# A change to a kernel

A Trainium2 kernel in raw Bass. Each change is traced through the code before it is run; then its result is given, and at the end why.

## The inputs

From the reference program:

~~~python
kernel_name = 'mk_lm_tower_d1_tok_ids4096_r4_4f096e'
~~~

The reference program's inputs, by name, type and shape:

~~~text
x: int32 [8, 512]
L0_tok_probs: float32 [8]
L0_tok_E_in: float32 [8, 50257, 32]
L0_tok_W_out: float32 [8, 1024, 32]
L0_attn_in_proj_w: float32 [1024, 4096]
L0_attn_conv_w: float32 [2048, 4]
L0_attn_conv_b: float32 [2048]
L0_attn_x_proj_w: float32 [96, 2048]
L0_attn_dt_proj_w: float32 [2048, 64]
L0_attn_dt_bias: float32 [2048]
L0_attn_A_log: float32 [2048, 16]
L0_attn_D_param: float32 [2048]
L0_attn_out_proj_w: float32 [1024, 2048]
L0_attn_dt_ln_w: float32 [64]
L0_attn_B_ln_w: float32 [16]
L0_attn_C_ln_w: float32 [16]
L0_ffn_W: float32 [1024, 1024]
L0_ffn_b: float32 [1024]
L0_ffn_A: float32 [64, 1024]
L0_ffn_B: float32 [1024, 64]
L0_ffn_gate_w: float32 [4, 1024]
L0_ffn_gate_b: float32 [4]
~~~

## The kernel

This version passes the check below. Parts that the changes do not touch are left out, as marked.

~~~python
from contextlib import ExitStack
import concourse.bass as bass
from concourse import mybir
ALU = mybir.AluOpType
ACT = mybir.ActivationFunctionType
AX = mybir.AxisListType
F32 = mybir.dt.float32
I32 = mybir.dt.int32
P = 128
TB = 4
GT = 4
HB = 2
# ... lines 13 to 18 left out
STEPS = 64
SLOTS = 4 * STEPS
# ... lines 21 to 77 left out
def ge(eng, sem, value):
    if value <= 0:
        return
    eng.wait_ge(sem, value)
class It:
    def __init__(self, b, nb):
        self.b = b
        self.nb = nb
        self.scan = 0 <= b < nb
        self.behind = 1 <= b <= nb
        self.ahead = b < nb - 1
        self.scan_before = 1 <= b <= nb
        self.ahead2 = b + 2 < nb
    def z_tiles(self):
        own = {slot: (self.b, tile) for slot, tile in Z_SLOT.items() if tile >= 4} if self.scan else {}
# ... lines 93 to 95 left out
        if self.ahead:
            own.update({slot: (self.b + 1, tile) for slot, tile in Z_SLOT.items() if tile < 4})
        return own
    def fills(self):
        b, rows = self.b, []
        if self.ahead:
# ... lines 102 to 109 left out
        rows += [(slot, "mx"[dt_in_x(4 * b + g + 1, g, i)], ("D", 4 * b + g + 1, i)) for slot, (g, i) in D_SLOT.items()
                 if (self.scan if g < 3 else self.ahead)]
        return sorted(rows)
    def tiles(self):
        rows = [(slot, "Z", bz, tile) for slot, (bz, tile) in self.z_tiles().items()]
        if self.ahead:
# ... lines 116 to 140 left out
def build(nc, ids, ein, wout, probs_col, w_in, conv_w, conv_b, wx, dtw, dt_bias, a_log, d_par, ln_w,
          w_o, w_f, ag, bt, gate_b, out):
    NB, L, H = out.shape
# ... lines 144 to 146 left out
    N = a_log.shape[2]
# ... lines 148 to 154 left out
    assert GROUPS * N == STEPS and L == TB * P
# ... lines 156 to 160 left out
    b_dram = nc.dram_tensor("b_rows", (NB, 1, N * L), F32, kind="Internal").ap()
# ... lines 162 to 164 left out
    with ExitStack() as ctx:
# ... lines 166 to 195 left out
        b_row = sb("b_row", [P, 4, L])
# ... lines 197 to 249 left out
        b_loaded = [sem(f"b_loaded{j}") for j in range(4)]
# ... lines 251 to 257 left out
        low_stored, out_stored, b_stored, bias_stored, consts, consts_w = (
            sem(n) for n in ("low_stored", "out_stored", "b_stored", "bias_stored", "consts", "consts_w"))
        hT_ready, back_mm, dt_mm, o_step, emb_mm, f_step, l3_mm, fl_mm, rt_mm, f_mm, e1_mm, e2_mm, e3_mm, x_mm, z_mm, xp_mm, bct_mm = (
            sem(n) for n in ("hT_ready", "back_mm", "dt_mm", "o_step", "emb_mm", "f_step", "l3_mm", "fl_mm", "rt_mm", "f_mm",
                             "e1_mm", "e2_mm", "e3_mm", "x_mm", "z_mm", "xp_mm", "bct_mm"))
        wt_mm, g_mm, chunk_mm, sums_mm, ag_mm, ag_done, bias_mm, bias_copied = (
            sem(n) for n in ("wt_mm", "g_mm", "chunk_mm", "sums_mm", "ag_mm", "ag_done", "bias_mm", "bias_copied"))
        m_free, x_free, f_free, p_free = sem("m_free"), sem("x_free"), sem("f_free"), sem("p_free")
        scan_done, stt_done, part_scaled, part_added, gate_done, routed, shifted, bc_done, c_copied, dt_done = (
            sem(n) for n in ("scan_done", "stt_done", "part_scaled", "part_added", "gate_done", "routed", "shifted", "bc_done",
                             "c_copied", "dt_done"))
        var1_done, mv2_done, rms_done, rstd1_done, rstd2_done, rrms_done, root_chain, rrms_chain, rstd1_near, rstd2_near, rrms_near, newton = (
            sem(n) for n in ("var1_done", "mv2_done", "rms_done", "rstd1_done", "rstd2_done", "rrms_done", "root_chain", "rrms_chain", "rstd1_near", "rstd2_near",
                             "rrms_near", "newton"))
        dev_done = sem("dev_done")
        e_chain, l_chain, conv_chain, sh_chain, rt_chain, bc_chain = (
            sem(n) for n in ("e_chain", "l_chain", "conv_chain", "sh_chain", "rt_chain", "bc_chain"))
        setup_v, setup_a, setup_p, wp_chain, wpc_ready, g_ready = (
            sem(n) for n in ("setup_v", "setup_a", "setup_p", "wp_chain", "wpc_ready", "g_ready"))
        exp_done, low_scaled, tap_done, silu_done, zsilu_done, sp_chain, sp_done, exp_scores, sums_copied, wt_evac, st_evac = (
            sem(n) for n in ("exp_done", "low_scaled", "tap_done", "silu_done", "zsilu_done", "sp_chain", "sp_done",
                             "exp_scores", "sums_copied", "wt_evac", "st_evac"))
        mul_done, dtu_done, yg_done = (sem(n) for n in ("mul_done", "dtu_done", "yg_done"))
        NCONST = 11
        before_first = It(-1, NB)
        block = ctx.enter_context(nc.Block())
        def pair_at(ba, q):
            return z_st[:, q % 2, :, :] if ba == 0 and q % 4 >= 2 else cz[:, q % 2, :, :]
        def run(step):
            for b in range(NB + 1):
                for s in range(STEPS):
                    step(It(b, NB), s)
        @block.sync
        def _(sp):
            def load_w(bb, pos, src):
                j, prev = pos % 4, pos - 4
                if prev < 0 and bb == 0:
                    sp.wait_ge(sums_mm, 2)
                elif prev % 24 < 16:
                    ge(sp, o_step, 32 * bb + 16 * (prev // 24) + prev % 24 + 1)
                else:
                    ge(sp, f_step, 16 * bb + 8 * (prev // 24) + prev % 24 - 16 + 1)
                sp.dma_start(w_ring[:, j, :], src).then_inc(w_loaded[j], 16)
            def load_y(bb, tp, half, kp):
                pos = 16 * tp + 8 * half + kp
                j = pos % 4
                ge(sp, o_step, 32 * bb + pos - 3)
                ge(sp, y_stored[kp % 2], 16 * (4 * bb + kp // 2 + 1))
                sp.dma_start(y_ring[:, j, :, :], y_dram[bb:bb + 1, 2 * kp:2 * kp + 2, :, tp * LH:(tp + 1) * LH]
                             .rearrange("o i p t -> p (o i) t")).then_inc(y_loaded[j], 16)
            def load_m(kind, batch, tile):
                place = ring[kind, batch, tile]
                j = place % 4
                if place >= 4:
                    kind_before, batch_before, tile_before = by_place[place - 4]
                    sp.wait_ge(x_mm if kind_before == "X" else z_mm, 16 * batch_before + tile_before + 1)
                if batch == 0 and tile % 4 == 0:
                    for part in (2 * (tile // 4), 2 * (tile // 4) + 1):
                        part += 0 if kind == "X" else 8
                        sp.wait_ge(m_stored[part % 4], 16 * (part // 4 + 1))
                sp.dma_start(m_ring[:, j, :], m_dram[tile if kind == "X" else 16 + tile]).then_inc(m_loaded[j], 16)
            def load_chunk(c, after):
                ge(sp, chunk_mm, after)
                sp.dma_start(chunks[chunk_at[c]][:, :, :], w_in[4 * c:4 * c + 4].rearrange("e p d -> p e d")) \
                    .then_inc(chunk_loaded[chunk_at[c]], 16)
            def load_dtw(gn):
                ge(sp, dt_mm, 4 * gn)
                gi = gn % GROUPS
                sp.dma_start(dtw_sb[0:R, :], dtw[:, gi * L:(gi + 1) * L]).then_inc(dtw_loaded, 16)
                sp.dma_start(dtw_sb[R:R + 1, :], bias_dram[:, gi * L:(gi + 1) * L]).then_inc(dtw_loaded, 16)
            def load_u(gn, gi, bn):
                ge(sp, mul_done, 64 * (gn - 1))
                for q in (2 * gi, 2 * gi + 1):
                    if bn == 0:
                        sp.wait_ge(first_stored[q % 4], 16 * (q // 4 + 1))
                    else:
                        sp.wait_ge(cz_stored[q % 2], 16 * (4 * (bn - 1) + gi + 1))
                sp.nop(nofuse=True)
                sp.dma_start(u_sb[:, gi % 2, :, :], xc_dram[bn:bn + 1, 4 * gi:4 * gi + 4, :, :]
                              .rearrange("o i p t -> p (o i) t")).then_inc(u_loaded[gi % 2], 16)
            def load_szg(b, g, pair):
# ... lines 339 to 344 stand in the diff
                sp.dma_start(idx[:, :], ids[bn]).then_inc(idx_loaded, 16)
            def step(it, s):
                bb = it.b - 1
                z_tiles = it.z_tiles()
                for slot in range(4 * s, 4 * s + 4):
                    if it.behind and slot in O_SLOT and O_SLOT[slot][3] == 0:
                        tp, half, kp, m = O_SLOT[slot]
                        if kp >= 0:
                            load_w(bb, 24 * tp + 8 * half + kp, w_o[8 * half + kp])
                            load_y(bb, tp, half, kp)
                        elif half == 0:
                            ge(sp, emb_mm, 4 * bb + 2 * tp)
                            sp.wait_ge(low_stored, 16 * (bb + 1))
                            sp.dma_start(lowTb[:, :, :, :].rearrange("p b k t -> p (b k t)"),
                                         low_dram[bb, :, tp * L:(tp + 1) * L]).then_inc(lowb_loaded, 16)
                    if it.behind and slot in W_SLOT and W_SLOT[slot][3] == 0:
                        tp, half, k, m = W_SLOT[slot]
                        load_w(bb, 24 * tp + 16 + 4 * half + k, w_f[4 * half + k])
                    if it.ahead and slot in X_SLOT:
                        load_m("X", it.b + 1, X_SLOT[slot])
                    if slot in z_tiles:
                        load_m("Z", *z_tiles[slot])
                    if it.b == 0 and slot in FOLD_SLOT and FOLD_SLOT[slot][1] == 15 and FOLD_SLOT[slot][0] < 7:
                        load_chunk(FOLD_SLOT[slot][0] + 1, 2 * FOLD_SLOT[slot][0] + 2)
                    if it.b == 0 and slot in SUMS_SLOT and SUMS_SLOT[slot][1] == 0:
                        half = SUMS_SLOT[slot][0]
                        if half:
                            sp.wait_ge(sums_mm, 1)
# ... lines 373 to 378 stand in the diff
                    load_idx(it.b + 2)
                if n == 2 and (it.scan if g < 3 else it.ahead):
                    load_dtw(G + 1)
                    if g < 3:
                        load_u(G + 1, g + 1, it.b)
                if n == 8 and g == 3 and it.ahead:
                    load_u(G + 1, 0, it.b + 1)
                if n == 14 and it.scan:
                    for p in range(2):
                        ge(sp, y_stored[p], 16 * G)
                    sp.nop(nofuse=True)
                    sp.dma_start(xcg[:, :, :], xc_dram[it.b:it.b + 1, 4 * g:4 * g + 4, :, :]
                                  .rearrange("o i p t -> p (o i) t")).then_inc(xcg_loaded, 16)
                    ge(sp, yg_done, 4 * G)
                    sp.nop(nofuse=True)
                    load_szg(it.b, g, 0)
                if n == 3 and (it.scan if g else it.scan_before):
                    gp, by = (g - 1) % GROUPS, it.b if g else it.b - 1
                    sp.wait_ge(yg_done, 4 * (G - 1) + 2)
                    sp.nop(nofuse=True)
                    load_szg(by, gp, 1)
            for dst, src in ((wout_sb, wout), (pc_sb, probs_col)):
                sp.dma_start(dst[:], src).then_inc(consts_w, 16)
            load_idx(0)
            for c in range(3):
                load_chunk(c, 0)
            for dst, src in ((a_sb[:], a_log), (cw_sb[:], conv_w), (cb_sb[:], conv_b), (dtb_sb[:], dt_bias), (d_sb[:], d_par),
                             (lnw_sb[:, 0:R], ln_w[:, 0:R]), (lnw_sb[:, R + 1:E + 1], ln_w[:, R:E]), (gb_sb[:], gate_b),
                             (wx_sb[:], wx), (ag_sb[:], ag), (bt_sb[0:LR, :], bt[0:LR, :])):
                sp.dma_start(dst, src).then_inc(consts, 16)
            load_idx(1)
            load_chunk(3, 2)
            for c in range(4):
                load_m("X", 0, c)
            load_chunk(4, 6)
            for c in range(4, 8):
                load_m("X", 0, c)
            sp.wait_ge(bias_stored, 16)
            load_dtw(0)
            for c in range(8, 16):
                load_m("X", 0, c)
            load_u(0, 0, 0)
            run(step)
        @block.gpsimd
        def _(pool):
            nc.gpsimd.memset(zero_sb, 0.0).then_inc(setup_p, 1)
            pool.wait_ge(setup_p, 1)
            nc.gpsimd.affine_select(out=ident[:, :], in_=zero_sb, compare_op=ALU.not_equal, fill=1.0, base=0,
                                    pattern=[[-1, P]], channel_multiplier=1).then_inc(setup_p, 1)
            nc.gpsimd.memset(ones_sb[:, :], 1.0).then_inc(setup_p, 1)
            nc.gpsimd.memset(bcn[:, :, R:R + 1], 1.0).then_inc(setup_p, 1)
            nc.gpsimd.memset(bc_sq[:, :, R:R + 1], 1.0).then_inc(setup_p, 1)
            nc.gpsimd.memset(lnw_sb[:, R:R + 1], 1.0).then_inc(setup_p, 1)
            nc.gpsimd.memset(eps_sb[:, 0:1], EPS_LN).then_inc(setup_p, 1)
            nc.gpsimd.memset(eps_sb[:, 1:2], EPS_RMS).then_inc(setup_p, 1)
            def gather(bb, tb):
                if tb == 0:
                    pool.wait_ge(idx_loaded, 16 * (bb + 1))
                ge(pool, e3_mm, bb)
                pool.nop(nofuse=True)
                nc.gpsimd.indirect_dma_start(
                    out=low[:, tb, :], out_offset=None, in_=ein,
                    in_offset=bass.IndirectOffsetOnAxis(ap=idx[:, tb:tb + 1], axis=0)).then_inc(low_loaded[tb], 16)
            def delta(gn, i):
                p = gn % 2
                pool.wait_ge(dt_done, 4 * gn + i + 1)
                if i == 0:
                    pool.wait_ge(u_loaded[p], 8 * (gn - p) + 16)
                nc.gpsimd.tensor_tensor(u_sb[:, p, i, :], u_sb[:, p, i, :], dt_sb[:, p, i, :], ALU.mult) \
                    .then_inc(dtu_done, 1)
            def add_part(S):
                tb = TB - 1
                if S < 0 or S % 16 in (0, 15):
                    return
                pool.wait_ge(part_scaled, scaled_count(S) + 1)
                if S % 16 > 1:
                    pool.wait_ge(part_added, pool_count(S - 1) + 1)
                nc.gpsimd.tensor_tensor(y_acc[:, tb, :], y_acc[:, tb, :], y_part[:, S % 2, :], ALU.add).then_inc(part_added, 1)
            def add_parts(S):
                if (S - 3) % 16 != 14:
# ... lines 459 to 494 left out
            def step(it, s):
                S, g, n = STEPS * it.b + s, s // 16, s % 16
                G = GROUPS * it.b + g
                if it.behind and not it.scan and s < 2:
                    add_parts(S)
                if it.scan:
                    pool.wait_ge(b_loaded[s % 4], 16 * (16 * it.b + s // 4 + 1))
                    for i in range(GT):
# ... lines 503 to 507 left out
                        nc.gpsimd.tensor_tensor(dBx[:, (4 * S + i) % NX, :], u_sb[:, g % 2, i, :], b_row[:, s % 4, :], ALU.mult) \
                            .then_inc(mul_done, 1)
                for slot in range(4 * s, 4 * s + 4):
                    if it.behind and slot in P_RS:
                        second_root(it.b - 1, P_RS[slot])
                    if it.ahead and slot == P_E2:
                        first_root(it.b + 1)
                    if it.ahead and slot == P_NORM:
                        project_root(it.b + 1)
                if n in (2, 4) and (it.scan if g else it.scan_before):
# ... lines 518 to 523 left out
                if n in (13, 15) and (it.scan if g < 3 else it.ahead):
# ... lines 525 to 538 left out
        def _(pe):
# ... lines 540 to 589 left out
            def states_transposed(it, s, tb):
                S, G = STEPS * it.b + s, GROUPS * it.b + s // 16
# ... lines 592 to 595 left out
                elif tb == 0:
                    pe.wait_ge(stt_done, stt_count(S - 1, 2) + 1)
                elif tb == 1:
# ... lines 599 to 605 left out
            def y_back(it, s, half):
                G = GROUPS * it.b + s // 16
                for i in (2 * half, 2 * half + 1):
                    if i == 0:
                        pe.wait_ge(stt_done, stt_count(STEPS * it.b + s, 0))
                    elif i >= 2:
# ... lines 612 to 759 left out
            def fill(it, slot):
# ... lines 761 to 781 left out
                if it.ahead:
# ... lines 783 to 797 left out
                if slot in D_SLOT:
                    g, i = D_SLOT[slot]
                    if it.scan if g < 3 else it.ahead:
                        dt_raw(GROUPS * it.b + g + 1, g, i)
            def fill_at(it, at):
                if at + LAG < SLOTS:
                    fill(it, at + LAG)
                elif it.b < NB:
                    fill(It(it.b + 1, NB), at + LAG - SLOTS)
            def step(it, s):
                back = s % 16 == 0 and (it.scan if s else it.scan_before)
# ... lines 809 to 813 left out
                for tb in range(TB):
                    if it.scan:
# ... lines 816 to 868 left out
        def _(dve):
# ... lines 870 to 937 left out
            def scores(bb, tp):
# ... lines 939 to 941 left out
                linked(sh_chain, base + 1, nc.vector.tensor_tensor(route[:, 0, :, :], fl_sb[:, :, LR:LC],
                                                                   rstd2[:, :].unsqueeze(2).to_broadcast([P, HB, NR]), ALU.mult))
# ... lines 944 to 946 left out
                nc.vector.tensor_tensor(route[:, 0, :, :], route[:, 0, :, :],
                                        route1[:, 0, :].unsqueeze(2).to_broadcast([P, HB, NR]), ALU.subtract) \
                    .then_inc(shifted, 1)
            def choose(bb, tp):
# ... lines 951 to 960 left out
                then(nc.vector.tensor_tensor(pr, ex, inv.unsqueeze(2).to_broadcast([P, HB, NR]), ALU.mult))
# ... lines 962 to 964 left out
                then(nc.vector.tensor_tensor(ex, pr, top.unsqueeze(2).to_broadcast([P, HB, NR]), ALU.is_lt))
# ... lines 966 to 969 left out
                for r, hi in enumerate((8, 16, 32, 64)):
                    ins = nc.vector.tensor_tensor(xm[:, :, lo:hi], fl_sb[:, :, lo:hi],
                                                  mk[:, :, r:r + 1].to_broadcast([P, HB, hi - lo]), ALU.mult)
# ... lines 973 to 987 left out
            def project_scale(ba):
                dve.wait_ge(rrms_done, ba + 1)
                for k, (lo, hi) in enumerate(cuts):
                    ins = nc.vector.tensor_tensor(bc_sq[:, :, lo:hi], bcn[:, :, lo:hi],
                                                  rms[:, k, :].unsqueeze(2).to_broadcast([P, TB, hi - lo]), ALU.mult)
                linked(bc_chain, 3 * ba + 3, ins)
                nc.vector.tensor_tensor(bcn[:, :, :], bc_sq[:, :, :], lnw_sb[:, :].unsqueeze(1).to_broadcast([P, TB, E + 1]), ALU.mult) \
                    .then_inc(bc_done, 1)
            def beside(it, slot):
# ... lines 997 to 1008 left out
                if it.ahead:
# ... lines 1010 to 1017 left out
                if slot in V_SUM:
                    g, i = V_SUM[slot]
                    if it.scan if g < 3 else it.ahead:
                        softplus_sum(GROUPS * it.b + g + 1, g, i)
                if it.b == 0 and slot == AG_SLOT + 7:
                    dve.wait_ge(ag_mm, 1)
                    nc.vector.scalar_tensor_tensor(out=ag_sb[:, :, :], in0=f_ps[:, 0, 0:LC].unsqueeze(1).to_broadcast([P, KH, LC]),
                                                   scalar=-1.0 / H, in1=ag_sb[:, :, :], op0=ALU.mult, op1=ALU.add).then_inc(ag_done, 1)
            def step(it, s):
                S, n = STEPS * it.b + s, s % 16
                last = it.scan if s else it.scan_before
                earlier = it.scan if s > 1 else it.scan_before
                for i in range(GT):
                    if it.scan:
                        dve.wait_ge(exp_done, 4 * S + i + 1)
                        dve.wait_ge(mul_done, 4 * S + i + 1)
# ... lines 1034 to 1045 left out
                if s == 1 and it.scan:
# ... lines 1047 to 1049 left out
                if n == 1 and it.scan:
# ... lines 1051 to 1072 left out
        def _(act):
# ... lines 1074 to 1091 left out
            def softplus_part(gn, g, i, part):
# ... lines 1093 to 1097 left out
                elif part == 1:
# ... lines 1099 to 1113 left out
            def b_broadcast(b, s):
                S, n, j = STEPS * b + s, s % 16, s % 4
                if s == 0:
                    act.wait_ge(b_stored, 16 * (b + 1))
                ge(act, mul_done, 4 * (S - 3))
                act.dma_start(b_row[:, j, :], b_dram[b:b + 1, 0, n * L:(n + 1) * L].to_broadcast([P, L])) \
                    .then_inc(b_loaded[j], 16)
            def tap(ba, c, bank):
# ... lines 1122 to 1126 left out
                elif c % 2 == 0 and q >= 4:
# ... lines 1128 to 1161 left out
            def scale_part(S):
                tb, b, n = TB - 1, S // STEPS, S % 16
# ... lines 1164 to 1206 left out
            def bc_copied(ba):
                act.wait_ge(bct_mm, ba + 1)
                ge(act, b_stored, 16 * ba)
                nc.scalar.activation(dtB[:, :], m_ps[0:R + 1 + N, :], ACT.Copy).then_inc(m_free, 1)
                act.wait_ge(m_free, m_fill["B", ba] + 1)
                act.dma_start(b_dram[ba:ba + 1, 0, :].rearrange("o (n t) -> (o n) t", n=N), dtB[R + 1:R + 1 + N, :]).then_inc(b_stored, 16)
# ... lines 1213 to 1245 left out
                act.wait_ge(fl_mm, 2 * bb + tp + 1)
                ge(act, routed, 2 * bb + tp)
                nc.scalar.activation(fl_sb[:, :, :], x_ps[:, 0:HB * LC].rearrange("p (b c) -> p b c", b=HB),
                                     ACT.Copy).then_inc(x_free, 1)
            def beside(it, slot):
                bb, ba = it.b - 1, it.b + 1
                if it.behind:
                    for tb in range(HB):
                        if slot - tb in A_O:
                            rows_copied(bb, *A_O[slot - tb], tb)
                    if slot in A_RS:
                        rows_scale(bb, A_RS[slot])
                    if slot in A_T:
                        turned_copied(bb, *A_T[slot])
                    if slot in A_FL:
                        scores_copied(bb, A_FL[slot])
                    if slot in A_EXP:
                        act.wait_ge(shifted, 2 * bb + A_EXP[slot] + 1)
                        nc.scalar.activation(route[:, 1, :, :], route[:, 0, :, :], ACT.Exp).then_inc(exp_scores, 1)
                    if slot in A_XM:
                        tp = A_XM[slot]
                        act.wait_ge(rt_mm, 2 * bb + tp + 1)
                        ge(act, f_mm, 2 * (2 * bb + tp))
                        nc.scalar.activation(xmT[:, :], m_ps[0:LR + 2, 0:LH], ACT.Copy).then_inc(m_free, 1)
                    if slot in A_OUT:
                        tp = A_OUT[slot]
                        act.wait_ge(f_free, f_fill(bb, tp, F_W + 1) + 1)
                        act.dma_start(out[bb:bb + 1, tp * LH:(tp + 1) * LH, :].rearrange("o (b p) h -> p (o b) h", p=P),
                                      res[:, :, :]).then_inc(out_stored, 16)
                if it.ahead:
                    if slot in (E1_SLOT + 5, E1_SLOT + 6):
                        low_copied(ba, slot - E1_SLOT - 5)
                    if slot == V_E2 + 1:
                        low_roots(ba)
                    if slot in (V_E2 + 5, V_E2 + 6):
                        low_times(ba, slot - V_E2 - 5)
                    if slot == A_NORM:
                        project_roots(ba)
                    if slot in (E3_SLOT + 5, E3_SLOT + 6):
                        normed_copied(ba, slot - E3_SLOT - 5)
                    if slot in A_TAP:
                        tap(ba, A_TAP[slot], m_ps[:, :])
                    if slot in A_SILU:
                        q = A_SILU[slot]
                        act.wait_ge(m_free, m_fill["X", ba, 2 * q + 1] + 1)
                        conv_silu(ba, q)
                        nc.scalar.preload_act_table_set(EXP_LN_SET)
                        conv_stored(ba, q)
                    if slot == BCT_SLOT + 6:
                        bc_copied(ba)
                if it.b == 0 and slot - 6 in FOLD_SLOT and FOLD_SLOT[slot - 6][1] % 8 == 7:
                    c, m = FOLD_SLOT[slot - 6]
                    fold_stored(c, m // 8)
                z_tiles, z_late = it.z_tiles(), It(it.b - 1, NB).z_tiles() if it.b else {}
                if slot - 6 in z_tiles:
                    z_copied(*z_tiles[slot - 6])
                if slot - 6 + SLOTS in z_late:
                    z_copied(*z_late[slot - 6 + SLOTS])
                z_silus = A_ZS if it.b else A_ZS_FIRST
                if slot in z_silus and it.scan:
                    z_silu(it.b, z_silus[slot])
                for part in range(3):
                    if slot - part in A_SP:
                        g, i = A_SP[slot - part]
                        if it.scan if g < 3 else it.ahead:
                            softplus_part(GROUPS * it.b + g + 1, g, i, part)
                if it.b == 0 and slot - 6 in SUMS_SLOT and SUMS_SLOT[slot - 6][1] == KH - 1:
                    sums_kept(SUMS_SLOT[slot - 6][0])
            def step(it, s):
                S, g, n = STEPS * it.b + s, s // 16, s % 16
                G = GROUPS * it.b + g
                for i in range(GT):
                    if i == 2 and 0 <= S - 2 < NB * STEPS and not by_vector(S - 2, TB - 1):
                        scale_part(S - 2)
                    if it.scan:
                        if n == 0:
                            act.wait_ge(dt_done, 4 * G + i + 1)
                        ge(act, scan_done, 4 * S + i - 1)
                        if S == 0 and i < 2:
                            act.wait_ge(p_free, 16)
# ... lines 1326 to 1336 stand in the diff
                    act.wait_ge(yg_done, 4 * (G - 1) + 2 * p + 2)
                    act.dma_start(y_dram[by:by + 1, 4 * gp + 2 * p:4 * gp + 2 * p + 2, :, :]
                                  .rearrange("o i p t -> p (o i) t"), xcg[:, 2 * p:2 * p + 2, :]) \
                        .then_inc(y_stored[p], 16)
            def taps(q):
                for c in (2 * q, 2 * q + 1):
                    tap(0, c, x_bank[c % 4])
            def silu_stored(q):
                act.wait_ge(p_free, 2 * q + 2)
                conv_silu(0, q)
                conv_stored(0, q)
            weights_turned()
            fold_stored(0, 0)
            fold_stored(0, 1)
            low_copied(0, 0)
            low_copied(0, 1)
            act.wait_ge(setup_p, 8)
            act.wait_ge(consts, 16 * NCONST)
            nc.scalar.activation(a_sb[:], a_sb[:], ACT.Exp).then_inc(setup_a, 1)
            fold_stored(1, 0)
            low_roots(0)
            low_times(0, 0)
            low_times(0, 1)
            fold_stored(1, 1)
            fold_stored(2, 0)
            normed_copied(0, 0)
            normed_copied(0, 1)
            act.wait_ge(bias_mm, 1)
            nc.scalar.activation(dtB[0:DT, 0:P], hT_ps[0:DT, 1, 0:P], ACT.Copy).then_inc(bias_copied, 1)
            act.wait_ge(bias_copied, 1)
            act.dma_start(bias_dram[0, :].rearrange("(c p) -> c p", p=P), dtB[0:DT, 0:P]).then_inc(bias_stored, 16)
            taps(0)
            taps(1)
            silu_stored(0)
            fold_stored(2, 1)
            taps(2)
            silu_stored(1)
            fold_stored(3, 0)
            taps(3)
            silu_stored(2)
            fold_stored(3, 1)
            taps(4)
            silu_stored(3)
            taps(5)
            silu_stored(4)
            taps(6)
            silu_stored(5)
            taps(7)
            silu_stored(6)
            silu_stored(7)
            nc.scalar.preload_act_table_set(EXP_LN_SET)
            act.wait_ge(setup_v, 1)
            project_roots(0)
            act.wait_ge(bias_stored, 16)
            bc_copied(0)
            softplus_parts(0, 3, 0)
            b_broadcast(0, 0)
            b_broadcast(0, 1)
            b_broadcast(0, 2)
            for i in range(1, GT):
                softplus_parts(0, 3, i)
            run(step)
            act.wait_ge(out_stored, 16 * 2 * NB)
def kernel(**inputs):
    import numpy as _np
    import concourse.bacc as _bacc
    from concourse import mybir as _mybir
    from concourse.bass_utils import run_bass_kernel_spmd as _run
    a = {k: _np.asarray(v) for k, v in inputs.items()}
    p, din, h, low = 128, 2048, 1024, 256
    laid = {
        "ids": a["x"].reshape(8, 4, p).transpose(0, 2, 1),
        "ein": a["L0_tok_E_in"].transpose(1, 0, 2).reshape(-1, low),
        "wout": a["L0_tok_W_out"].transpose(0, 2, 1).reshape(2, p, h).transpose(1, 0, 2),
        "probs_col": _np.repeat(a["L0_tok_probs"], 32).reshape(2, p).T,
        "w_in": a["L0_attn_in_proj_w"].reshape(8, p, 32, p).transpose(2, 1, 0, 3).reshape(32, p, h),
        "conv_w": a["L0_attn_conv_w"].reshape(16, p, 4).transpose(1, 0, 2),
        "conv_b": a["L0_attn_conv_b"].reshape(16, p).T,
        "wx": a["L0_attn_x_proj_w"].T.reshape(16, p, 96).transpose(1, 0, 2),
        "dtw": a["L0_attn_dt_proj_w"].T,
# ... lines 1417 to 1435 left out
~~~

## The check

Each version is built for the chip and then run in the instruction-level simulator with its race detector on. The run must end, and the outputs must be finite and agree with the reference within bounds. A version can fail by a data race, a semaphore race, a deadlock, NaN or inf, wrong values, a read of memory that it has not written, or a refusal by the build. The simulator fills memory that was never written with NaN and refuses most reads of bytes that still belong to an earlier tile.

## Change 1, to the kernel above

~~~diff
--- before.py
+++ after.py
@@ -339,6 +339,13 @@
                 sp.wait_ge(z_stored[pair], 16 * (4 * b + g + 1))
                 sp.dma_start(szg[:, :, :], sz_dram[b:b + 1, 4 * g + 2 * pair:4 * g + 2 * pair + 2, :, :]
                               .rearrange("o i p t -> p (o i) t")).then_inc(szg_loaded, 16)
+            def load_b_row(b, s):
+                S, n, j = STEPS * b + s, s % 16, s % 4
+                if s == 0:
+                    sp.wait_ge(b_stored, 16 * (b + 1))
+                ge(sp, mul_done, 4 * (S - 3))
+                sp.dma_start(b_row[:, j, :], b_dram[b:b + 1, 0, n * L:(n + 1) * L].to_broadcast([P, L])) \
+                    .then_inc(b_loaded[j], 16)
             def load_idx(bn):
                 for tb in range(TB):
                     ge(sp, low_loaded[tb], 16 * bn)
@@ -373,6 +380,11 @@
                         else:
                             sp.wait_ge(chunk_mm, 16)
                         sp.dma_start(w_ring[:, :, :], w_f[4 * half:4 * half + 4].rearrange("k p c -> p k c")).then_inc(wf_loaded, 16)
+                if s + 3 < STEPS:
+                    if it.scan:
+                        load_b_row(it.b, s + 3)
+                elif it.ahead:
+                    load_b_row(it.b + 1, s + 3 - STEPS)
                 g, n = s // 16, s % 16
                 G = GROUPS * it.b + g
                 if it.ahead2 and s == GATHER_AT - 4:
@@ -1326,11 +1338,6 @@
                         nc.scalar.activation(dA_ps[:, i % 2, :], dt_sb[:, g % 2, i, :], ACT.Exp,
                                              scale=a_sb[:, 4 * g + i, n:n + 1]).then_inc(exp_done, 1)
                     beside(it, 4 * s + i)
-                if s + 3 < STEPS:
-                    if it.scan:
-                        b_broadcast(it.b, s + 3)
-                elif it.ahead:
-                    b_broadcast(it.b + 1, s + 3 - STEPS)
                 if n in (3, 5) and (it.scan if g else it.scan_before):
                     gp, p = (g - 1) % GROUPS, n // 2 - 1
                     by = it.b if g else it.b - 1
~~~

### Trace

1. The diff, hunk by hunk.
- Hunk 1 adds `load_b_row(b, s)` on the SP queue. It reads `b_dram[b]`, writes `b_row[:, j]`, waits on `b_stored` (only when s == 0) and `mul_done`, and increments `b_loaded[j]`.
- Hunk 2 calls it once per SP step, for step s + 3, before the idx, dtw, u, xcg and szg loads.
- Hunk 3 removes the matching `b_broadcast` calls from the ACT step. The three ACT preamble calls `b_broadcast(0, 0)`, `(0, 1)` and `(0, 2)` stay.

2. Operands. The new DMA has the shape and dtype of the old one: `[P, L]` F32, a repeated DRAM source and an SBUF destination. SP may issue a plain copy through HWDGE, like ACT. No space changes and every name exists in the enclosing scope. Closed by `sp.dma_start(b_row[:, j, :], b_dram[...].to_broadcast([P, L]))`.

3. Reuse of `b_row`. Does the SP load overwrite a row still being read? At SP step 1, S = 4, j = 0 and the wait is `mul_done >= 4`, all four products of step 0. At step 30 of b = 0, S = 33, j = 1 and the wait is 120, which covers steps 0 to 29; slot 1 was last used by step 29. At step 63 of b = 0, the call is (1, 2): S = 66, j = 2, wait 252, covering step 62, the last user. The slot is free each time.

4. `b_loaded` now has increments from two queues. Could two DMAs fill one wait? j = 0 gets 16 from the ACT preamble; SP adds the next 16 only after `mul_done >= 4`, and Pool reaches that only after `pool.wait_ge(b_loaded[s % 4], 16 * (16 * it.b + s // 4 + 1))`, which is 16. The same holds for j = 1 and 2. Slot 3 is incremented only by SP. No mixed count.

5. Who orders the read of `b_dram`? The writer is `bc_copied(0)` on ACT: `act.dma_start(b_dram[ba:ba + 1, 0, :]..., dtB[R + 1:R + 1 + N, :]).then_inc(b_stored, 16)`. The old readers were on ACT behind `if s == 0: act.wait_ge(b_stored, 16 * (b + 1))`, executed in `b_broadcast(0, 0)`; all later ACT broadcasts inherited it by queue order.

6. First SP call: SP step 0, b = 0, gives `load_b_row(0, 3)`. S = 3, n = 3, j = 3. `if s == 0` is false, so no `b_stored` wait. `ge(sp, mul_done, 4 * (3 - 3))` is a wait for 0, and `ge` returns at `if value <= 0`. The DMA has no wait of its own.

7. Do earlier SP waits supply the order? The preamble waits are `chunk_mm` 2 and 6, `m_stored` for the X folds, `x_mm` up to 12 (X tile 15 follows tile 11, if places run in order), `bias_stored` 16, `dt_mm` none, and in `load_u(0, 0, 0)` `first_stored[0]` and `[1]` at 16. The ACT preamble issues the bias store and the conv stores before `bc_copied(0)`; none of them follows the `b_stored` completion. `first_stored` comes from conv tiles q = 0 and 1, whereas ACT still has `silu_stored(2)` to `silu_stored(7)`, `project_roots(0)` and `bc_copied(0)` ahead.

8. Could a slot 0 to 3 fill in SP step 0 close it? Behind-branches are off at b = 0. A Z load with tile 0 would need `m_stored` for parts 8 and 9, folds issued from ACT's `beside` at slot 6 or later, thus after its `b_stored` wait. But the slot tables are left out, and a printed wait on `b_stored` is nowhere in SP before this call. Chunk and X loads wait on PE counters, whose batch 0 preamble values precede the store. Nothing printed orders the read.

9. Later calls. S = 4 needs `mul_done >= 4`; those products follow `b_loaded[0]`, whose DMA followed `b_stored >= 16`. That path is ordered. For b = 1, `load_b_row(1, 0)` at step 61 waits `b_stored` 32, and steps 1 to 3 follow on SP. Only (0, 3) is exposed.

10. Hang? SP now blocks each step on `mul_done >= 4 * S_now`, while PE fills run `LAG` slots ahead. `LAG` and the fill tables are left out, so this stays undecided. The exposed DMA has no wait, so it issues before any such cycle could bind.

11. Weighing. The certain fault is the row 3 read of `b_dram[0]` on SP, unordered with ACT's store and most likely ahead of it. It would carry unwritten NaN bytes into `b_row[:, 3]`, but with the race detector on, the unordered DRAM pair is the expected first report. An uninitialised read or NaN is the second possibility, a hang the third.

Verdict before the run: it fails with a data race (chance of passing: 4 in 100).

### Result

The version produced NaN or inf.

~~~text
NonfiniteError: b_rows has 65536 nan elements, 100%
~~~

## Trying a fix

Steps 6, 7 and 11 found this. The 65536 elements are 100% NaN, so `load_b_row(0, 3)` read `b_rows` before even the first store. SP's first row load needs `b_stored >= 16`; later SP loads inherit it.

~~~diff
--- before.py
+++ after.py
@@ -342,5 +342,5 @@
             def load_b_row(b, s):
                 S, n, j = STEPS * b + s, s % 16, s % 4
-                if s == 0:
+                if s == 0 or (b == 0 and s == 3):
                     sp.wait_ge(b_stored, 16 * (b + 1))
                 ge(sp, mul_done, 4 * (S - 3))
~~~

The row 3 load now waits for 16 on `b_stored`, which `bc_copied(0)` supplies; all X tiles and chunks 0 to 4 are issued before it. The next store waits for that same count, so the wait has no uncounted racing increment. The main risk is a hidden deadlock: SP is throttled by `mul_done` while PE fills run `LAG` slots ahead, and `LAG` and the `dBx` depth are left out. A pass is still more likely. Chance of passing: 76 in 100.

The patched version passed the check.

The run confirms that one added wait on `b_stored` before the first SP row load is enough for the check, and that the feared deadlock does not occur in the simulator; the patched version was not run on a chip. That fear rested on the left-out `LAG` and `dBx` depth. The patch cures the fault and keeps the move to SP whole. It gives up only the freedom of SP to pass this point before the store has landed.

## Why change 1 failed

The rule is that a DMA reading what another DMA writes must be issued only after that write is known complete, here by the writer's completion semaphore at its full count, through a wait on its own queue or a chain of waits that follows that one. The Trainium skill's DMA page states it. Before the change, the broadcasts all sat on ACT behind the wait in `b_broadcast(0, 0)`, and queue order passed that wait on to the later ones. A chip is exposed too: nothing orders the read there either, so stale DRAM bytes could enter `b_row[:, 3]` and then `dBx`, with nothing in the kernel to report it.

The trace in hindsight. Step 11 ranked the report by kind: "the unordered DRAM pair is the expected first report", with no rule for that order. Steps 6 and 7 had already shown the missing wait, and that `silu_stored` calls, `project_roots(0)` and `bc_copied(0)` were still ahead on ACT. The read was thus likely to come first in time, when no byte of `b_rows` exists. The check's text says unwritten memory is filled with NaN, and a race needs the second access as well. That pointed to NaN.

Step 7's list of SP waits also omits that of `load_idx(1)` on `low_loaded`; it does not order the read either. Step 10 left a hang open. The patched version keeps the same `mul_done` waits and ended in the simulator, so that run did not hang. The counts of steps 3 and 9 hold.

To carry over. When a series of DMA reads moves to another queue while its first calls stay behind, check that the first moved call still has the wait on the writer that it used to inherit by queue order, or another wait ordered behind it. If the read would run before any write to the DRAM tensor, expect this simulator to be able to report NaN rather than the race.
